# State-space scan with top-6 mixture of experts and routed rows

A Trainium2 kernel in raw Bass, and a series of changes to it. Each change is traced through the code, then its result is given.

Five engine programs in one block run a block-wise state-space scan (`BLK` = 8 blocks of `SL` = 32 tiles) beside a routed expert layer, and every cross-engine order is a semaphore count. The vector engine computes `slot`, gpsimd scatters 96 row tiles from `XN` into `xg_d`, and the sync engine loads them with the expert weights for 80 pairs of two-layer matmuls whose results go to `yg_d`. In the second-to-last and last blocks and after them, gpsimd gathers those rows back into a ring of `RING` = 18 buffers. For each of 16 token tiles the tensor engine sums four gathered rows in PSUM and raises `rows_summed`, while the vector engine adds the other two and then that sum into `XN`, raising `comb` three times per tile. The projected scan output is added last and each tile is stored.

## The inputs

The reference program's inputs, by name, type and shape:

~~~text
L0_attn_x: float32 [2, 1024, 256]
L0_attn_norm_w: float32 [256]
L0_attn_norm_b: float32 [256]
L0_attn_x_proj_w: float32 [256, 256]
L0_attn_dt_proj_w: float32 [256, 128]
L0_attn_dt_proj_b: float32 [256]
L0_attn_A_log: float32 [256, 64]
L0_attn_D_param: float32 [256]
L0_attn_out_proj_w: float32 [256, 256]
L0_ffn_gate_w: float32 [64, 256]
L0_ffn_gate_bias: float32 [64]
L0_ffn_w_up_shared: float32 [256, 512]
L0_ffn_w_down_shared: float32 [512, 256]
L0_ffn_w1_experts: float32 [64, 256, 128]
L0_ffn_w2_experts: float32 [64, 128, 256]
~~~

## The kernel

This version passes the check below. Parts that the changes do not touch are left out, as marked.

~~~python
import numpy as np
import concourse.bass as bass
from concourse import mybir
from contextlib import ExitStack
P = 128
T = 2048
NBATCH = 2
L = T // NBATCH
D = 256
N = 64
RANK = 128
PERIOD = 64
EXPERTS, TOPK, GROUPS, TOPG = 64, 6, 8, 4
INTER, SHARED = 128, 512
SCALE = 2.5
EPS = 1e-5
BIG = 1e30
TT = T // P
BLK = 8
CH = D // BLK
PAIRS = CH // 2
SL = NBATCH * PAIRS
GRP = 8
PRE = 1
NPRE = PRE * SL
LATE = (BLK - 1) * SL + 7
COMB = 2
ON_PE = 4
EARLY = 16
MBUF = 3
NPAIR = 80
SLOTS = SL // 2 * (BLK - 1 - PRE)
REST = 14
FIRST = 2
DEFER = 0
NMT = 2 * NPAIR
NXT = NMT
DLEAD, GLEAD, ULEAD = 2, 4, 3
SUB = 4
NPK = 4
NGS = 4
GSLEAD = 8
YPART = {1: (0, 6), 3: (6, 11), 5: (11, 16)}
assert LATE == (BLK - 1) * SL + GSLEAD - 1 and NMT >= (T * TOPK + EXPERTS * (P - 1)) // P
PARTS = 3
ROWS = PARTS * 2 * SUB
RING = 18
def state_space_and_experts(nc, x, xprojT, dtT, vecs, A_l, outT, gateT, gbias, w_up, w_down, w_exp, out):
    f32, bf16 = mybir.dt.float32, mybir.dt.bfloat16
    i32, u32 = mybir.dt.int32, mybir.dt.uint32
    ALU, ACT, AX = mybir.AluOpType, mybir.ActivationFunctionType, mybir.AxisListType
    ctx = ExitStack()
    with ctx:
        def sb(name, shape, dt=f32):
            return ctx.enter_context(nc.sbuf_tensor(name, shape, dt))
        def sem(name):
            return ctx.enter_context(nc.semaphore(name))
        pk_d = nc.dram_tensor("pk_d", (NBATCH * D // (2 * SUB), P, 512), bf16, kind="Internal").ap()
        xg_d = nc.dram_tensor("xg_d", (NXT * P, D), f32, kind="Internal").ap()
        xs_d = nc.dram_tensor("xs_d", (T, D), f32, kind="Internal").ap()
        yg_d = nc.dram_tensor("yg_d", (NMT * P, D), f32, kind="Internal").ap()
        g_d = nc.dram_tensor("g_d", (D, NBATCH, L), f32, kind="Internal").ap()
        ys_d = nc.dram_tensor("ys_d", (D, NBATCH, L), f32, kind="Internal").ap()
        map_d = nc.dram_tensor("map_d", (2 * P, 1), u32, kind="Internal").ap()
        X = sb("X", [P, TT, D])
        XN = sb("XN", [P, TT, D])
        xnT = sb("xnT", [P, 2, T])
        vec = sb("vec", [P, 2, 4])
        wn = sb("wn", [P, TT, TOPK])
        slot = sb("slot", [P, TOPK, TT], i32)
        emap = sb("emap", [1, 2 * P], u32)
        ident = sb("ident", [P, P])
# ... lines 73 to 75 left out
        CB = sb("CB", [P, NBATCH, PERIOD, 32])
        H = sb("H", [P, 2 * GRP, L])
        U = sb("U", [P, 4, L])
        GS = sb("GS", [P, 2, L])
        PK = sb("PK", [P, NPK, 512], bf16)
        sel = sb("sel", [P, SUB, P], bf16)
        YS = sb("YS", [P, 2, P])
        XG = sb("XG", [P, MBUF, 2, D])
        WE = sb("WE", [P, MBUF, 2, 2 * INTER + D])
        W1 = WE[:, :, :, 0:2 * INTER].rearrange("p a u (k i) -> p a u k i", k=2)
        W2 = WE[:, :, :, 2 * INTER:]
        XT = sb("XT", [P, 2, 2, P])
        RL = sb("RL", [P, 2, P])
        AS = sb("AS", [P, 2, P])
        YO = sb("YO", [P, MBUF, 2, D])
        ps = ctx.enter_context(nc.psum_tensor("ps", [P, 8, 512], f32))
# ... lines 92 to 119 left out
        OH = [H[:, 8 + k // 2, k % 2 * 512:(k % 2 + 1) * 512].bitcast(bf16) for k in range(TOPK)]
# ... lines 121 to 166 left out
        dt_done = sem("dt_done")
        g_done = sem("g_done")
        first_t = sem("first_part_of_dt")
        first_g = sem("first_part_of_g")
        rest_t = sem("rest_of_dt")
        rest_g = sem("rest_of_g")
        second_t = sem("second_part_of_dt")
        second_g = sem("second_part_of_g")
        split_t = sem("split_of_dt")
        split_g = sem("split_of_g")
        xn2_ready = sem("xn2_ready")
        oh_sc = sem("oh_sc")
        wn_summed = sem("wn_summed")
        pos_ready = sem("pos_ready")
        parts_stored = sem("parts_stored")
        oh_ready = sem("oh_ready")
        prefix_mm = sem("prefix_mm")
        map_ready = sem("map_ready")
        map_stored = sem("map_stored")
        map_loaded = sem("map_loaded")
        slots_ready = sem("slots_ready")
        scattered = sem("scattered")
        chain = sem("chain")
        pchain = sem("pchain")
        aneg_ready = sem("aneg_ready")
        dt_bcast = sem("dt_bcast")
        g_bcast = sem("g_bcast")
        a_ready = sem("a_ready")
        g_used = sem("g_used")
        u_pool = sem("u_pool")
        scan_done = sem("scan_done")
        y_filled = sem("y_filled")
        y_evac = sem("y_evac")
        moe_T = sem("moe_T")
        moe_xT = sem("moe_xT")
        moe_L1 = sem("moe_L1")
        moe_relu = sem("moe_relu")
        moe_sq = sem("moe_sq")
        moe_L2 = sem("moe_L2")
        moe_out = sem("moe_out")
        dwo_ready = sem("dwo_ready")
        y_turned = sem("y_turned")
        up_mm = sem("up_mm")
# ... lines 210 to 212 left out
        fin_free = sem("fin_free")
        comb = sem("comb")
        scaled_ident = sem("scaled_ident")
        rows_summed = sem("rows_summed")
# ... lines 217 to 228 left out
        s_y = [sem(f"y_{k}_loaded") for k in ("first_half", "second_half", "last_block", "last_groups")]
        s_g = [sem(f"rows_gathered{b}") for b in range(RING)]
        s_os = [sem(f"out_stored{b}") for b in range(2)]
        def row(n):
            n %= RING
            return WE[:, n // 4, n % 4 // 2, n % 2 * D:(n % 2 + 1) * D] if n < 12 else XG[:, (n - 12) // 2, n % 2, :]
        def at_least_0(value):
            return max(value, 0) if isinstance(value, int) else value
        def vector_tile(i):
            return i < NPRE or i >= LATE or i % 4 == 3
        def on_gpsimd(it, c):
            return not vector_tile(it * SL + c) if isinstance(it, int) else c % 4 != 3
        def by_gpsimd(it, c):
            if isinstance(it, int):
                return sum(not vector_tile(i) for i in range(it * SL + c))
            return (it - PRE) * (SL // 4 * 3) + c // 4 * 3 + min(c % 4, 3)
        def by_vector(it, c):
            if isinstance(it, int):
                return sum(vector_tile(i) for i in range(it * SL + c))
            return NPRE + (it - PRE) * (SL // 4) + c // 4
# ... lines 249 to 256 left out
        def dma_slot(c):
            return c // 2 % NGS
        def act_slot(c):
            return c // 4 % 2
        def g_rows_dma(it, c):
            return on_gpsimd(it, c) and c % 2 == 0
        def g_copy_act(it, c):
            return on_gpsimd(it, c) and c % 4 == 1
        def two_g(it, c):
            return isinstance(it, int) and (it * SL + c < NPRE or it * SL + c >= LATE)
        def half_g(it, c):
            return not two_g(it, c) and not on_gpsimd(it, c)
        def a_tile(c):
            return ps[:, 2 * (c % 2):2 * (c % 2) + 2, :].rearrange("p a c -> p (a c)")
        def copy_step(i, k):
            return {(NPRE + 1, 0): 28, (NPRE + 1, 1): 29, (NPRE + 5, 0): 30}.get((i, k), i - 8 + 2 * k)
        def copies(it, s):
            n = it * SL + s if isinstance(it, int) else 3 * SL + s
            return [(k, i - n + s) for i in range(n, n + 10) for k in range(2)
                    if NPRE <= i < LATE and i % 4 == 1 and copy_step(i, k) == n]
        def beyond(it, c):
            return isinstance(it, int) and it * SL + c >= BLK * SL
        PAIR_SLOT = [n for n in range(FIRST, SLOTS - 2) if (n - FIRST) % REST != REST - 1][:NPAIR]
        assert len(PAIR_SLOT) == NPAIR
        def pair_in(n):
            return PAIR_SLOT.index(n) if n in PAIR_SLOT else None
        def pairs_until(n):
            return sum(a <= n for a in PAIR_SLOT)
        def rows_in(s):
            return [((s - COMB) // 2, ON_PE // 2 * (s % 2) + k) for k in range(ON_PE // 2)] if COMB <= s < COMB + 2 * TT else []
        def sums(t):
            return ps[:, 6, 0:D]
        def added(t, k):
            return 3 * t + k - ON_PE + 1
        block = ctx.enter_context(nc.Block())
        JOBS = ([(kind, 2 * g + h, who) for g in range(4) for kind, who in (("xn2T", "dve"), ("xnT", "act")) for h in range(2)]
# ... lines 293 to 297 left out
        JN = {(k, q): n for n, (k, q, _) in enumerate(JOBS)}
        def bank_user(n):
            return n - 8 if n < 36 else n - 4
        def job_bank(n):
            return n % 8 if n < 36 else n - 36
        assert JN["prefix", 0] == 32 and JN["dt", 4] == 36 and [job_bank(JN["B", q]) for q in (2, 3)] == [4, 5]
        SH_FIRST, SH_LAST = 12, 24
        def shared_bank(step):
            return 4 + step % 2 if step < SH_LAST else 6
        def evac_no(n):
            return sum(1 for _, _, c in JOBS[:n + 1] if c == JOBS[n][2])
        @block.sync
        def _(sp):
# ... lines 311 to 325 left out
            def store_zeros(first, last):
                for c in range(first, last):
                    sp.dma_start(zr[:, 8 * c:8 * c + 8, :], zeros).then_inc(zeros_stored, 16)
# ... lines 329 to 334 left out
            def load_rates(block_no, b):
                sp.dma_start(Acur[:, b, :], Aneg[:, bass.ds(block_no * PAIRS, PAIRS)]).then_inc(s_acur[b], 16)
# ... lines 337 to 384 left out
            def load_inputs(p):
                sp.dma_start(XG[:, p % MBUF, :, :],
                             xg_d[p * 2 * P:(p + 1) * 2 * P, :].rearrange("(u p) d -> p u d", p=P))\
                    .then_inc(s_mx[p % MBUF], 16)
            def experts_of(p):
                return [sp.value_load(emap[0:1, bass.ds(p * 2 + u, 1)], min_val=0, max_val=EXPERTS - 1)
                        for u in range(2)]
            def load_weights(es, p):
                for u in range(2):
                    sp.dma_start(WE[:, p % MBUF, u, :],
                                 w_exp[bass.ds(es[u], 1)].rearrange("e p n -> (e p) n")).then_inc(s_we[p % MBUF], 16)
            def store_group(F, blk, s):
                par = s // GRP % 2
                sp.wait_ge(y_evac, F + 1)
                b, half = (s // PAIRS), (s // GRP) % 2
                for d2 in range(2):
                    dst = ys_d.rearrange("(k w g q) b (r c) -> k w b q r g c", k=BLK, w=2, q=2, r=PERIOD)
                    dst = dst[bass.ds(blk, 1), half, b, d2].rearrange("k r g c -> (k r) g c")
                    src = YS[d2:P - 1 + d2:2, par, :].rearrange("r (g c) -> r g c", g=GRP)
                    sp.dma_start(dst, src).then_inc(s_ys[par], 16)
            def body(it, moe):
                for s in range(SL):
                    if it == 0 and s == 20:
                        sp.wait_ge(sh_copied, TT)
                        sp.dma_start(xs_d.rearrange("(k p) d -> p k d", p=P), X[:, :, :]).then_inc(xs_stored, 16)
                    if it == BLK - 2 and s == 0:
                        sp.dma_start(XN[:, :, :], xs_d.rearrange("(k p) d -> p k d", p=P)).then_inc(x_again, 16)
                    if it == PRE and s == 2 * FIRST - 4:
                        sp.wait_ge(scattered, 16 * TT * TOPK)
                        for p in range(MBUF):
                            load_inputs(p)
                            load_weights(experts_of(p), p)
                    if s % PAIRS == 0:
                        if not beyond(it, s + PAIRS):
                            sp.wait_ge(scan_done, it * SL + s)
                            load_rates(it + s // PAIRS, 1 - s // PAIRS)
                    if s % SUB == 0:
                        q = s // SUB + NPK - 1
                        if not beyond(it, q * SUB):
                            sp.wait_ge(dt_bcast, it * SL + (q - NPK + 1) * SUB + 1)
                            load_sub(it + q // (SL // SUB), q % (SL // SUB))
                    c = s + GSLEAD
                    if not beyond(it, c) and g_rows_dma(it, c):
                        n = by_gpsimd(it, c - 2 * NGS)
                        sp.wait_ge(xs_stored, 16)
                        if not isinstance(n, int) or it * SL + c - 2 * NGS >= NPRE:
                            sp.wait_ge(u_pool, n + 3)
                        load_g(it + c // SL, c % SL)
                    if s % GRP == GRP - 1:
                        F = it * 4 + s // GRP - 1
                        if not (isinstance(F, int) and F < 0):
                            ps_, pblk = ((s - GRP), it) if s >= GRP else (s - GRP + SL, it - 1)
                            store_group(F, pblk, ps_)
                    if it == BLK - 1 and s == 2 * GRP - 1:
                        sp.wait_ge(u_pool, by_gpsimd(BLK, 0) + 2)
                        for par in range(2):
                            sp.wait_ge(s_ys[par], 32 * ((BLK - 1) * 2))
                        sp.dma_start(yT[:, 0, :, :], ys_d[0:P, :, :]).then_inc(s_y[0], 16)
                        sp.dma_start(yT[0:P - CH, 1, :, :], ys_d[P:D - CH, :, :]).then_inc(s_y[1], 16)
                    if it == BLK - 1 and s == 26:
                        for par in range(2):
                            sp.wait_ge(s_ys[par], 32 * (BLK * 2 - 1))
                        sp.dma_start(yT[P - CH:, 1, 0, :], ys_d[D - CH:D, 0, :]).then_inc(s_y[2], 16)
                    if moe and s % 2 == 1:
                        n = (it - PRE) * (SL // 2) + s // 2
                        done, taken = pair_in(n - 2), pair_in(n)
                        if done is not None and done + MBUF < NPAIR:
                            es = experts_of(done + MBUF)
                            sp.wait_ge(moe_L2, done + 2)
                            load_weights(es, done + MBUF)
                        if taken is not None and taken + MBUF < NPAIR:
                            sp.wait_ge(moe_T, taken + 1)
                            load_inputs(taken + MBUF)
                        if done is not None:
                            sp.wait_ge(moe_out, done + 3)
                            sp.dma_start(yg_d[done * 2 * P:(done + 1) * 2 * P, :].rearrange("(u p) d -> p u d", p=P),
                                         YO[:, done % MBUF, :, :]).then_inc(s_mo[done % MBUF], 16)
# ... lines 462 to 471 left out
            for k in range(TT):
                sp.wait_ge(out_ready, k + 1)
                sp.dma_start(out[k * P:(k + 1) * P, :], XN[:, k, :]).then_inc(s_os[k % 2], 16)
            for par in range(2):
                sp.wait_ge(s_os[par], 16 * TT // 2)
# ... lines 477 to 481 left out
        def _(pool):
            nc.gpsimd.memset(CB[:, :, :, :], 0.0).then_inc(zero_set, 1)
            nc.gpsimd.memset(ident[:, :], 0.0).then_inc(pchain, 1)
            nc.gpsimd.memset(sel[:, :, :], 0.0).then_inc(pchain, 1)
            pool.wait_ge(pchain, 1)
            nc.gpsimd.affine_select(out=ident[:, :], in_=ident[:, :], compare_op=ALU.not_equal, fill=1.0,
                                    base=0, pattern=[[-1, P]], channel_multiplier=1).then_inc(consts, 1)
# ... lines 489 to 497 left out
                           allow_small_or_imprecise_dtypes=True).then_inc(consts, 1)
            nc.gpsimd.iota(pid, pattern=[[P, 2]], base=0, channel_multiplier=1,
                           allow_small_or_imprecise_dtypes=True).then_inc(consts, 1)
            pool.wait_ge(pchain, 4)
            tv = tri.rearrange("p (g h) -> p g h", g=GROUPS)
            nc.gpsimd.affine_select(out=tv, in_=tv, compare_op=ALU.is_gt, fill=0.0, base=0,
                                    pattern=[[1, GROUPS], [-1, GROUPS]], channel_multiplier=0)\
                .then_inc(consts, 1)
            nc.gpsimd.affine_select(out=ltri, in_=ltri, compare_op=ALU.is_gt, fill=0.0, base=0,
                                    pattern=[[1, P]], channel_multiplier=-1).then_inc(consts, 1)
            pool.wait_ge(consts, 6)
            for a in range(PARTS):
                for g in range(4):
                    pool.wait_ge(sel_ready, 4 * a + g)
                    v = sel[32 * g:32 * g + 32, :, :].rearrange("p j (h n) -> p j h n", h=2)
                    nc.gpsimd.affine_select(out=v, in_=v, compare_op=ALU.not_equal, fill=1.0, base=-2 * SUB * a,
                                            pattern=[[-2, SUB], [-1, 2], [0, N]], channel_multiplier=1)\
                        .then_inc(sel_ready, 1)
            pool.wait_ge(sel_ready, 4 * PARTS)
            def scatter(n):
                k, t = n // TT, n % TT
                pool.indirect_dma_start(xg_d, bass.IndirectOffsetOnAxis(ap=slot[:, k, t:t + 1].bitcast(u32), axis=0),
                                        XN[:, t, :], None).then_inc(scattered, 16)
            def body(it):
                for s in range(SL):
                    c = s + GLEAD
                    if not beyond(it, c) and on_gpsimd(it, c):
                        rows = gslot[dma_slot(c)] if g_rows_dma(it, c) else GS[:, act_slot(c), :]
                        if g_rows_dma(it, c):
                            pool.wait_ge(s_gs[dma_slot(c)], (by_dma(it, c) - dma_slot(c)) * 32 // NGS + 32)
                        else:
                            pool.wait_ge(g_copied, 2 * by_act(it, c) + 2)
                        pool.wait_ge(scan_done, it * SL + c - 3)
                        b = c // PAIRS % NBATCH
                        nc.gpsimd.tensor_tensor(U[:, c % 4, :], rows, B2[:, b * L:(b + 1) * L],
                                                ALU.mult).then_inc(u_pool, 1)
                    i = it * SL + c - NPRE
                    if 0 <= i < 4 * (DEFER // 3) and i % 4 != 2:
                        scatter(TT * TOPK - DEFER + i // 4 * 3 + min(i % 4, 2))
                    n = it * SL + c - (LATE - EARLY)
                    if n == 0:
                        for par in range(MBUF):
                            pool.wait_ge(s_mo[par], 16 + 16 * len(range(par, NPAIR, MBUF)))
                    if 0 <= n < EARLY:
                        gather(n)
            def gather(n):
                t, k = n // TOPK, n % TOPK
                if t >= 3 and k < ON_PE:
                    pool.wait_ge(rows_summed, t - 2)
                elif t >= 3:
                    pool.wait_ge(comb, added(t - 3, k))
                pool.indirect_dma_start(row(n), None, yg_d,
                                        bass.IndirectOffsetOnAxis(ap=slot[:, k, t:t + 1].bitcast(u32), axis=0))\
                    .then_inc(s_g[n % RING], 16)
            def weight(k):
                pool.wait_ge(oh_ready, TOPK)
                if k >= 2:
                    pool.wait_ge(wn_summed, k - 1)
                nc.gpsimd.tensor_tensor(weighted[k % 2], OH[k], sc, ALU.mult).then_inc(oh_sc, 1)
            for k in range(TOPK):
                weight(k)
            pool.wait_ge(slots_ready, 1)
            pool.wait_ge(zeros_stored, 16 * (NXT // 8 + 4))
            for n in range(TT * TOPK - DEFER):
                scatter(n)
            for it in range(PRE):
                body(it)
            for it in range(PRE, BLK - 1):
                body(it)
            body(BLK - 1)
            for n in range(EARLY, TT * TOPK):
                gather(n)
        @block.scalar
        def _(act):
            act.wait_ge(stats_ready, 1)
            nc.scalar.activation(rstd[:, :, :], rtmp[:, :, :], ACT.Sqrt).then_inc(sqrt_ready, 1)
            for t in range(TT):
                act.wait_ge(xn_ready, t + 1)
                nc.scalar.activation(XN2[:, t, :], XN[:, t, :], ACT.Copy, scale=rstd[:, 1, t:t + 1]).then_inc(xn2_ready, 1)
            for q in range(8):
                act.wait_ge(job_done, JN["xnT", q] + 1)
# ... lines 579 to 590 left out
            def exp_of(q):
                act.wait_ge(z_ready, q + 1)
                nc.scalar.activation(e_t[q], e_t[q], ACT.Exp).then_inc(exp_ready, 1)
# ... lines 594 to 691 left out
            def body(it, moe):
                for s in range(SL):
                    if not beyond(it, s + DLEAD):
                        decay(it, s + DLEAD)
                    if it == 0 and s % 2 == 1 and SH_LAST + s // 2 < 2 * TT:
                        shared_steps(SH_LAST + s // 2, SH_LAST + s // 2 + 1)
                    i = s // 2
                    n = (it - PRE) * (SL // 2) + i
                    done, middle, taken = ((pair_in(n - k) if moe and s % 2 == 0 else None) for k in (2, 1, 0))
                    if done is not None:
                        outputs(done)
                    if middle is not None:
                        m = middle + 1
                        act.wait_ge(moe_L1, m)
                        nc.scalar.activation(RL[:, :, :], ps[:, 4, 0:2 * P].rearrange("p (u t) -> p u t", u=2), ACT.Relu)\
                            .then_inc(moe_relu, 1)
                        act.wait_ge(moe_relu, m)
                        act.wait_ge(moe_L2, m)
                        nc.scalar.activation(AS[:, :, :], RL[:, :, :], ACT.Square).then_inc(moe_sq, 1)
                    if taken is not None:
                        act.wait_ge(moe_T, taken + 1)
                        nc.scalar.copy(XT[:, :, :, :].rearrange("p u k t -> p (u k t)"), ps[:, 6, :]).then_inc(moe_xT, 1)
                    for k, c in copies(it, s):
                        act.wait_ge(ga_bcast, 2 * by_act(it, c) + k + 1)
                        if k == 0 and not (isinstance(it, int) and it * SL + c - 8 < NPRE):
                            act.wait_ge(u_pool, by_gpsimd(it, c - 8) + 3)
                        nc.scalar.copy(GS[:, act_slot(c), 512 * k:512 * k + 512], ps[:, 5, :]).then_inc(g_copied, 1)
                    if it == BLK - 1 and s in (20, 21):
                        if s == 20:
                            act.wait_ge(s_y[0], 16)
                        turn(0, s - 20, 0, PERIOD // 4)
                    if it == BLK - 1 and s == SL - 1:
                        act.wait_ge(s_y[1], 16)
                        act.wait_ge(s_y[2], 16)
                        turn(1, 0, 0, PERIOD // 4)
                    if it == BLK - 1:
                        for t, k in rows_in(s + 1):
                            scale_ident(t * ON_PE + k)
                    if s % GRP == 5:
                        evac_group(it * 4 + s // GRP - 1, (s // GRP - 1) % 2)
# ... lines 732 to 741 left out
            body(BLK - 1, False)
            for t, k in rows_in(SL + 1):
                scale_ident(t * ON_PE + k)
            evac_group(BLK * 4 - 1, 1)
# ... lines 746 to 749 left out
        def _(dve):
            count = [0]
            def link(ins):
                count[0] += 1
                ins.then_inc(chain, 1)
                dve.wait_ge(chain, count[0])
            V = nc.vector
# ... lines 757 to 764 left out
            link(ins)
            link(V.tensor_scalar(rtmp[:, 0, :], mv[:, :, 1], EPS, None, ALU.add))
            link(V.reciprocal(nwt[:, 0, :], rtmp[:, 0, :]))
            link(V.tensor_tensor(nwt[:, 0, :], nwt[:, 0, :], mv[:, :, 1], ALU.mult))
            V.tensor_scalar(rtmp[:, 1, :], nwt[:, 0, :], EPS, None, ALU.add).then_inc(stats_ready, 1)
            dve.wait_ge(sqrt_ready, 1)
            link(V.reciprocal(rstd[:, :, :], rstd[:, :, :]))
# ... lines 772 to 785 left out
            def steps_of_two(h):
                two = (2 * h, 2 * h + 1)
                for q in two:
# ... lines 789 to 791 left out
                    for c in range(2):
                        n = JN["dt", 2 * q + c]
                        dve.wait_ge(job_done, n + 1)
                        V.tensor_scalar(z_t[q][:, 512 * c:512 * c + 512], ps[:, job_bank(n), :], vec[:, h, 2:3], None, ALU.add)\
                            .then_inc(dve_evac, 1)
                    dve.wait_ge(dve_evac, evac_no(n))
                    V.scalar_tensor_tensor(e_t[q], z_t[q], -1.0, z_t[q], ALU.mult, ALU.min).then_inc(z_ready, 1)
                for q in two:
                    b = q % 2
                    dve.wait_ge(exp_ready, q + 1)
                    if q >= 2:
                        dve.wait_ge(second_g, q - 1)
                    link(V.tensor_scalar(u_t[b], e_t[q], 1.0, None, ALU.add))
                    link(V.scalar_tensor_tensor(u_t[b], u_t[b], -1.0, e_t[q], ALU.add, ALU.subtract))
                for q in two:
# ... lines 807 to 836 left out
            g1, g2, g3, gs, pen = (small[:, 128 * n:128 * n + 128] for n in range(5))
            link(V.tensor_scalar(sc, sc, 1.0, None, ALU.add))
            link(V.reciprocal(sc, sc))
            dve.wait_ge(first_t, 2)
            dve.wait_ge(second_t, 2)
            link(V.tensor_tensor(t64(scb), t64(sc), bias_b.unsqueeze(1).broadcast_to((P, TT, EXPERTS)), ALU.add))
            dve.wait_ge(a_exp, 1)
            V.tensor_scalar(Aneg[:, 0:P], Aneg[:, 0:P], -1.0, None, ALU.mult).then_inc(aneg_ready, 1)
            V.memset(Aneg[:, P:], 0.0).then_inc(aneg_ready, 1)
            bc8 = lambda a: a.unsqueeze(2).broadcast_to((P, P, 8))
# ... lines 847 to 864 left out
            link(V.tensor_scalar(pen, g2, TOPG - 0.5, BIG, ALU.is_lt, ALU.mult))
            link(V.tensor_scalar(pen, pen, -BIG, None, ALU.add))
            link(V.tensor_tensor(t8(scb), t8(scb), bc8(pen), ALU.add))
            top = g1.rearrange("p (t e) -> p t e", e=8)
# ... lines 869 to 879 left out
            dve.wait_ge(g_stored, 16 * 2)
            for k in range(TOPK):
                V.tensor_tensor(t64(OH[k]), iob, idf[:, :, k:k + 1].broadcast_to((P, TT, EXPERTS)),
                                ALU.is_equal).then_inc(oh_ready, 1)
            for k in range(TOPK):
                dve.wait_ge(oh_sc, k + 1)
                V.tensor_reduce(wn[:, :, k], t64(weighted[k % 2]), AX.X, ALU.add).then_inc(wn_summed, 1)
            dve.wait_ge(wn_summed, TOPK)
            wsum = small[:, 640:656]
            link(V.tensor_reduce(wsum, wn[:, :, :], AX.X, ALU.add))
            link(V.tensor_scalar(wsum, wsum, 1e-20, None, ALU.add))
            link(V.reciprocal(wsum, wsum))
            link(V.tensor_scalar(wsum, wsum, SCALE, None, ALU.mult))
            link(V.tensor_tensor(wn[:, :, :], wn[:, :, :], wsum.unsqueeze(2).broadcast_to((P, TT, TOPK)), ALU.mult))
            dve.wait_ge(act_evac, evac_no(JN["prefix", 3]))
            run = t64(rb)
# ... lines 896 to 903 left out
            V.memset(one, 1.0)
            link(V.tensor_scalar(nt, run[:, TT - 1, :], float(P - 1), None, ALU.add))
            link(V.tensor_copy(nti, nt))
            link(V.tensor_scalar(nti, nti, 7, None, ALU.logical_shift_right))
            link(V.tensor_copy(nt, nti))
            link(V.tensor_tensor_scan(incl, one, nt, 0.0, ALU.mult, ALU.add))
            link(V.tensor_tensor(nt, incl, nt, ALU.subtract))
            link(V.tensor_scalar(nt, nt, float(P), None, ALU.mult))
            V.tensor_tensor(t64(pos), t64(pos), nt.unsqueeze(1).broadcast_to((P, TT, EXPERTS)), ALU.add).then_inc(pos_ready, 1)
            for c in range(2):
                link(V.tensor_scalar(one, incl, pid[:, c:c + 1], None, ALU.is_le))
                link(V.tensor_reduce(small[:, 810 + c:811 + c], one, AX.X, ALU.add))
            link(V.tensor_scalar(small[:, 810:812], small[:, 810:812], float(EXPERTS - 1), None, ALU.min))
            V.tensor_copy(mapv[:, :], small[:, 810:812]).then_inc(map_ready, 1)
            dve.wait_ge(pos_ready, 1)
            def summed(k, src):
                return V.tensor_reduce(rc[:, 256 + 16 * k:272 + 16 * k], t64(src), AX.X, ALU.add)
            for k in range(TOPK):
                link(V.tensor_tensor(weighted[k % 2], OH[k], pos, ALU.mult))
                link(summed(k, weighted[k % 2]))
            V.tensor_copy(slot[:, :, :], rc[:, 256:256 + 96].rearrange("p (k t) -> p k t", k=TOPK))\
                .then_inc(slots_ready, 1)
            dve.wait_ge(zeros_stored, 16 * (NXT // 8 + 4))
# ... lines 927 to 963 left out
            def body(it, moe):
                for s in range(SL):
                    scan(it, s)
                    if not beyond(it, s + 1) and half_g(it, s + 1):
                        product(it, s + 1, 1)
                    if not beyond(it, s + ULEAD) and not on_gpsimd(it, s + ULEAD):
                        product(it, s + ULEAD, 0)
                    if it == BLK - 1:
                        two_of_a_row_block(s)
            def combine(t, k):
                n = t * TOPK + k
                dve.wait_ge(s_g[n % RING], 16 * (n // RING + 1))
                if t == 0 and k == ON_PE:
                    dve.wait_ge(x_again, 16)
                else:
                    dve.wait_ge(comb, added(t, k) - 1)
                V.scalar_tensor_tensor(XN[:, t, :], row(n), wn[:, t, k:k + 1], XN[:, t, :], ALU.mult, ALU.add)\
                    .then_inc(comb, 1)
            def two_of_a_row_block(s):
                t = (s - COMB) // 2
                if COMB <= s < COMB + 2 * TT:
                    if t and s % 2 == 0:
                        add_sum(t - 1)
                    combine(t, ON_PE + s % 2)
            def add_sum(t):
                dve.wait_ge(rows_summed, t + 1)
                dve.wait_ge(comb, 3 * t + 2)
                V.tensor_tensor(XN[:, t, :], sums(t), XN[:, t, :], ALU.add).then_inc(comb, 1)
            for c in range(ULEAD):
                if c == 2:
                    dve.wait_ge(second_t, 3)
                product(0, c, 0)
            dve.wait_ge(first_t, 3)
            for it in range(PRE):
                body(it, False)
            for it in range(PRE, BLK - 1):
                body(it, True)
            body(BLK - 1, False)
            for s in (SL, SL + 1):
                two_of_a_row_block(s)
            add_sum(TT - 1)
            dve.wait_ge(comb, 3 * TT)
            for t in range(TT):
                dve.wait_ge(fin_mm, t + 1)
                V.tensor_tensor(XN[:, t, :], ps[:, t % 7, 0:D], XN[:, t, :], ALU.add)\
                    .then_inc(out_ready, 1)
        @block.tensor
        def _(pe):
            mm = nc.tensor.matmul
            def shared_step(s):
                q, i = s // 8, s % 8
                o = ps[:, shared_bank(s), :]
                if s > SH_LAST:
                    if i <= 4:
                        pe.wait_ge(up_sq, 4 * q + i)
                    else:
                        pe.wait_ge(sh_copied, 4 * q + i - 4)
                elif i < 2:
                    pe.wait_ge(sh_copied, at_least_0(4 * q - 2 + i + 1))
                elif i < 6:
                    pe.wait_ge(up_sq, 4 * q + i - 1)
                else:
                    pe.wait_ge(sh_copied, 4 * q + i - 5)
                if i < 4:
                    for k in range(2):
                        ins = nc.tensor.matmul(o, wup[:, k, i * P:(i + 1) * P], xnT[:, k, 512 * q:512 * q + 512],
                                               start=(k == 0), stop=(k == 1))
                    ins.then_inc(up_mm, 1)
                else:
                    pe.wait_ge(up_sq, 4 * q + 4)
                    for k in range(4):
                        nc.tensor.matmul(o[:, 0:D], hid[k][:, (i - 4) * P:(i - 3) * P], wdn[:, k, :],
                                         start=(k == 0), stop=False)
                    t = 4 * q + i - 4
                    pe.wait_ge(dwo_ready, 2)
                    for h in range(2):
                        nc.tensor.matmul(o[:, 0:D], xnT[:, h, t * P:(t + 1) * P], dwo[:, h, :], start=False, stop=False)
                    ins = nc.tensor.matmul(o[:, 0:D], ident[:, :], X[:, t, :], start=False, stop=True)
                    ins.then_inc(sh_mm, 1)
            for n, (kind, q, _) in enumerate(JOBS):
# ... lines 1044 to 1054 left out
                if kind in ("xnT", "xn2T"):
                    if n == 0:
                        pe.wait_ge(consts, 1)
                    src = XN if kind == "xnT" else XN2
                    h, g4 = q % 2, q // 2
                    pe.wait_ge(xn_ready if kind == "xnT" else xn2_ready, 4 * g4 + 4)
# ... lines 1061 to 1087 left out
                else:
                    if q == 0:
                        pe.wait_ge(oh_ready, TOPK)
                        pe.wait_ge(consts, 6)
                    for k in range(TOPK):
                        ins = mm(bank, ltri if q < 2 else onesb, OH[k][:, 512 * (q % 2):512 * (q % 2) + 512],
                                 start=(k == 0), stop=(k == TOPK - 1))
                ins.then_inc(job_done, 1)
            for s in range(SH_FIRST, SH_LAST):
# ... lines 1097 to 1112 left out
            def parts_for(it, c):
                q = c // SUB
                pe.wait_ge(s_pk[q % NPK], (it * (SL // SUB // NPK) + q // NPK + 1) * 16)
            def spread(g, c, bank):
                return mm(ps[:, bank, :], sel[32 * g:32 * g + ROWS, c % SUB, :],
                          PK[32 * g:32 * g + ROWS, c // SUB % NPK, :], start=True, stop=True)
# ... lines 1119 to 1123 left out
            def bcast_g(it, c, k):
                v = by_vector(it, c)
                parts_for(it, c)
                if two_g(it, c):
                    pe.wait_ge(g_used, 2 * v)
                    if it * SL + c >= LATE:
                        pe.wait_ge(moe_relu, NPAIR)
                        pe.wait_ge(g_copied, 2 * by_act(BLK, 0))
                    spread(2, c, 4)
                    spread(3, c, 5).then_inc(g_bcast, 2)
                else:
                    pe.wait_ge(g_used, 2 * v + k)
                    spread(2 + k, c, 4).then_inc(g_bcast, 1)
            def bcast_ga(it, c, k):
                a = by_act(it, c)
                parts_for(it, c)
                if isinstance(it, int) and it * SL + c == NPRE + 1:
                    pe.wait_ge(g_used, 2 * NPRE)
                if k or not isinstance(a, int) or a:
                    pe.wait_ge(g_copied, 2 * a + k)
                spread(2 + k, c, 5).then_inc(ga_bcast, 1)
            def body(it, moe):
                for s in range(SL):
                    i = s // 2
                    n = (it - PRE) * (SL // 2) + i
                    done, middle, taken = ((pair_in(n - k) if moe and s % 2 == 0 else None) for k in (2, 1, 0))
                    if not beyond(it, s + DLEAD):
                        bcast_dt(it, s + DLEAD)
                    for k, c in ((1, s + 2), (0, s + GLEAD)):
                        if not beyond(it, c) and half_g(it, c):
                            if moe and pairs_until(n - 1):
                                pe.wait_ge(moe_relu, pairs_until(n - 1))
                            elif isinstance(it, int) and it == BLK - 1:
                                pe.wait_ge(moe_relu, NPAIR)
                            bcast_g(it, c, k)
                    if s % 2 == 1:
                        for k, c in copies(it, s):
                            bcast_ga(it, c, k)
                    if done is not None:
                        second_layer(done, pairs_until(n - 1))
                    if middle is not None:
                        c = s + 3 - s % 4
                        pe.wait_ge(g_used, 2 * by_vector(it, c) + 1 + s % 4 // 2)
                        pe.wait_ge(moe_xT, middle + 1)
                        pe.wait_ge(s_we[middle % MBUF], middle // MBUF * 32 + 32)
                        for u in range(2):
                            for k in range(2):
                                ins = mm(ps[:, 4, u * P:(u + 1) * P], W1[:, middle % MBUF, u, k, :], XT[:, u, k, :],
                                         start=(k == 0), stop=(k == 1))
                        ins.then_inc(moe_L1, 1)
                    if taken is not None:
                        pe.wait_ge(s_mx[taken % MBUF], taken // MBUF * 16 + 16)
                        pe.wait_ge(moe_out, pairs_until(n - 2) + 2)
                        for k in range(4):
                            ins = nc.tensor.transpose(ps[:, 6, k * P:(k + 1) * P],
                                                      XG[:, taken % MBUF, k // 2, k % 2 * P:(k % 2 + 1) * P], ident[:, :])
                        ins.then_inc(moe_T, 1)
                    F = it * 4 + s // GRP - 1
                    if not (isinstance(F, int) and F < 0) and s % GRP in YPART:
                        y_rows(F, (s // GRP * GRP - GRP) % SL, *YPART[s % GRP])
                    if not beyond(it, s + GLEAD) and two_g(it, s + GLEAD):
                        bcast_g(it, s + GLEAD, 0)
                    if it == 0 and s % 2 == 0 and SH_LAST + s // 2 < 2 * TT:
                        shared_step(SH_LAST + s // 2)
                    if it == BLK - 1:
                        for t, k in rows_in(s):
                            add_row(t, k)
                    if s % 2 == 0:
                        for k, c in copies(it, s):
                            bcast_ga(it, c, k)
            def add_row(t, k):
                n = t * TOPK + k
                if n == 0:
                    pe.wait_ge(moe_out, NPAIR + 2)
                if t and k == 0:
                    pe.wait_ge(comb, 3 * t)
                pe.wait_ge(scaled_ident, t * ON_PE + k + 1)
                pe.wait_ge(s_g[n % RING], 16 * (n // RING + 1))
                ins = mm(sums(t), scaled[(t * ON_PE + k) % len(scaled)], row(n), start=(k == 0), stop=(k == ON_PE - 1))
                if k == ON_PE - 1:
                    ins.then_inc(rows_summed, 1)
            def second_layer(p, copied):
                pe.wait_ge(moe_sq, p + 1)
                pe.wait_ge(moe_xT, copied)
                for u in range(2):
                    ins = mm(ps[:, 6, u * D:(u + 1) * D], AS[:, u, :], W2[:, p % MBUF, u, :], start=True, stop=True)
                ins.then_inc(moe_L2, 1)
            pe.wait_ge(sel_ready, 12)
# ... lines 1212 to 1221 left out
            def project(t, h):
                return mm(ps[:, t % 7, 0:D], xnT[:, h, t * P:(t + 1) * P], wo[:, h, :], start=(h == 0), stop=(h == 1))
            for s in (SL, SL + 1):
                for t, k in rows_in(s):
                    add_row(t, k)
            y_rows(BLK * 4 - 1, SL - GRP, 0, 16)
            pe.wait_ge(g_used, 2 * by_vector(BLK, 0))
# ... lines 1229 to 1231 left out
            for t in range(TT // 2):
                pe.wait_ge(out_ready, at_least_0(t - 6))
                if t == 6:
                    pe.wait_ge(comb, 3 * TT)
                project(t, 0)
                project(t, 1).then_inc(fin_mm, 1)
# ... lines 1238 to 1246 left out
def kernel(**inputs):
# ... lines 1248 to 1252 left out
    def rows(m):
        return m.reshape(2, P, -1).transpose(1, 0, 2)
# ... lines 1255 to 1270 left out
    args = [nc.dram_tensor(k, v.shape, mybir.dt.from_np(v.dtype), kind="ExternalInput").ap() for k, v in arrays.items()]
    args.append(nc.dram_tensor("out_dram", (T, D), mybir.dt.float32, kind="ExternalOutput").ap())
# ... lines 1273 to 1276 left out
~~~

## The check

Each version is built for the chip and then run in the instruction-level simulator with its race detector on. The run must end, and the outputs must be finite and agree with the reference within bounds. A version can fail by a data race (a PSUM bank conflict among them), a semaphore race, a deadlock, NaN or inf, wrong values, a read of memory that it has not written, or a refusal by the build. The simulator fills memory that was never written with NaN and refuses most reads of bytes that still belong to an earlier tile.

## Change 1, to the kernel above

~~~diff
--- before.py
+++ after.py
@@ -999,10 +999,7 @@
             for it in range(PRE, BLK - 1):
                 body(it, True)
             body(BLK - 1, False)
-            for s in (SL, SL + 1):
-                two_of_a_row_block(s)
-            add_sum(TT - 1)
-            dve.wait_ge(comb, 3 * TT)
+            dve.wait_ge(comb, TT * TOPK)
             for t in range(TT):
                 dve.wait_ge(fin_mm, t + 1)
                 V.tensor_tensor(XN[:, t, :], ps[:, t % 7, 0:D], XN[:, t, :], ALU.add)\
@@ -1185,9 +1182,6 @@
                         bcast_g(it, s + GLEAD, 0)
                     if it == 0 and s % 2 == 0 and SH_LAST + s // 2 < 2 * TT:
                         shared_step(SH_LAST + s // 2)
-                    if it == BLK - 1:
-                        for t, k in rows_in(s):
-                            add_row(t, k)
                     if s % 2 == 0:
                         for k, c in copies(it, s):
                             bcast_ga(it, c, k)
~~~

The change removes the in-loop `add_row` calls on the tensor engine and the vector engine's closing `two_of_a_row_block` and `add_sum` calls, and makes its last `comb` wait `TT * TOPK`. Two things are to be checked: whether the remaining `combine` and `add_sum` calls raise `comb` to every count awaited, and whether the remaining `add_row` calls raise `rows_summed` as far as `add_sum` and `gather` require.

`SL` is 32, so `two_of_a_row_block` now runs only for `s` up to 31. Steps 2 to 31 give 30 `combine` calls (t = 0 to 14), and the even steps 4 to 30 give `add_sum(0)` to `add_sum(13)`, 14 calls. `comb` can reach 44, while the closing `dve.wait_ge(comb, TT * TOPK)` asks for 96. That wait cannot be met, but it stands after `body(BLK - 1, False)`, and the vector queue stops before it.

The remaining `add_row` calls come from `for s in (SL, SL + 1)`, where `rows_in` yields only t = 15. They raise `rows_summed` once, after the tensor engine's whole last block. At step 4 of that block the vector engine runs `add_sum(0)`, which waits for `rows_summed` 1 with `comb` at 2. `add_row(15, 0)` waits for `comb` 45, which needs calls behind `add_sum(0)`. Gpsimd also stops: gather 18 (t = 3, k = 0) awaits `rows_summed` 1, so the rows of t = 15 are never gathered. The circle is closed and the kernel deadlocks.

Verdict: it deadlocks.

Result: the version deadlocked.

~~~text
DeadlockException: Deadlock detected!
simulate(): machine quiescent with 43 timeline(s) still parked — deadlock:
  core 0 I-13786: parked on DeviceAcquire { device: Engine { engine: PE, component: WAIT_STAGE }, role: OTHER, parts: DeviceParts { mask: 65535, mode: 0 } }
  core 0 I-13786: parked on SemWait { wait: SyncWait { sync_type: semaphore, id: 161, ant_name: Some("scan_done"), wait_mode: sem_ge_imm, wait_value: Some(230), wait_reg: None }, receive_overhead_ns: 29 }
  core 0 I-13787: parked on DeviceAcquire { device: Engine { engine: PE, component: WAIT_STAGE }, role: OTHER, parts: DeviceParts { mask: 65535, mode: 0 } }
  core 0 I-13788: parked on DeviceAcquire { device: Engine { engine: PE, component: WAIT_STAGE }, role: OTHER, parts: DeviceParts { mask: 65535, mode: 0 } }
[cut]
~~~

## Change 2, to the kernel above

~~~diff
--- before.py
+++ after.py
@@ -27,6 +27,7 @@
 COMB = 2
 ON_PE = 4
 EARLY = 16
+IN_FLIGHT = 2
 MBUF = 3
 NPAIR = 80
 SLOTS = SL // 2 * (BLK - 1 - PRE)
@@ -185,7 +186,7 @@
         map_stored = sem("map_stored")
         map_loaded = sem("map_loaded")
         slots_ready = sem("slots_ready")
-        scattered = sem("scattered")
+        scattered = [sem(f"scattered{b}") for b in range(IN_FLIGHT)]
         chain = sem("chain")
         pchain = sem("pchain")
         aneg_ready = sem("aneg_ready")
@@ -410,7 +411,8 @@
                     if it == BLK - 2 and s == 0:
                         sp.dma_start(XN[:, :, :], xs_d.rearrange("(k p) d -> p k d", p=P)).then_inc(x_again, 16)
                     if it == PRE and s == 2 * FIRST - 4:
-                        sp.wait_ge(scattered, 16 * TT * TOPK)
+                        for b in range(IN_FLIGHT):
+                            sp.wait_ge(scattered[b], 16 * TT * TOPK // IN_FLIGHT)
                         for p in range(MBUF):
                             load_inputs(p)
                             load_weights(experts_of(p), p)
@@ -516,8 +518,10 @@
             pool.wait_ge(sel_ready, 4 * PARTS)
             def scatter(n):
                 k, t = n // TT, n % TT
+                if n >= IN_FLIGHT:
+                    pool.wait_ge(scattered[n % IN_FLIGHT], 16 * (n // IN_FLIGHT))
                 pool.indirect_dma_start(xg_d, bass.IndirectOffsetOnAxis(ap=slot[:, k, t:t + 1].bitcast(u32), axis=0),
-                                        XN[:, t, :], None).then_inc(scattered, 16)
+                                        XN[:, t, :], None).then_inc(scattered[n % IN_FLIGHT], 16)
             def body(it):
                 for s in range(SL):
                     c = s + GLEAD
~~~

The change replaces the semaphore `scattered` with a list of `IN_FLIGHT` semaphores used in turn, makes `scatter` wait on its own entry before issuing, and makes the sync engine wait on every entry. Two things are to be checked: whether the sync engine's waits cover all `TT * TOPK` scatters before `load_inputs` reads `xg_d`, and whether each count awaited in `scatter` comes only from earlier scatters on that entry.

`TT * TOPK` is 96 and `DEFER` is 0, so the loop `for n in range(TT * TOPK - DEFER)` issues all 96 scatters, and the guard in gpsimd's `body` admits none. Entry `n % IN_FLIGHT` takes 48 of them, 768 increments. The sync engine waits for `16 * TT * TOPK // IN_FLIGHT` = 768 on both entries at `it == PRE`, `s == 0`, ahead of its first `load_inputs`. Each total needs every engine's share of all 48 scatters, so `xg_d` is complete when read. The later reload of `XN` from `xs_d` follows on the same sync program, so it cannot overwrite a scatter's source.

Before scatter `n`, the scatters issued on its entry are `n - 2`, `n - 4` and so on, `n // 2` in number, with `16 * (n // 2)` increments between them. The wait asks for exactly that sum. For `n = 2` it is 16, and scatter 0 alone feeds `scattered[0]`, since scatter 1 uses the other entry. Only full landing reaches the count, and nothing but issued transfers is needed to reach it.

Verdict: it passes the check.

Result: the version passed the check.

## Change 3, on top of change 2

~~~diff
--- before.py
+++ after.py
@@ -550,6 +550,9 @@
                     pool.wait_ge(rows_summed, t - 2)
                 elif t >= 3:
                     pool.wait_ge(comb, added(t - 3, k))
+                if n >= IN_FLIGHT:
+                    landed = n - IN_FLIGHT
+                    pool.wait_ge(s_g[landed % RING], 16 * (landed // RING + 1))
                 pool.indirect_dma_start(row(n), None, yg_d,
                                         bass.IndirectOffsetOnAxis(ap=slot[:, k, t:t + 1].bitcast(u32), axis=0))\
                     .then_inc(s_g[n % RING], 16)
~~~

The change makes `gather(n)` wait, from `n = IN_FLIGHT` on, for the `s_g` count of gather `n - IN_FLIGHT` before issuing its own transfer. Two things are to be checked: whether `16 * (landed // RING + 1)` on `s_g[landed % RING]` is reached exactly when that gather has landed, and whether the added waits in `body` on gpsimd depend on nothing that needs a later gpsimd instruction.

`RING` is 18, and gather `m` adds 16 to `s_g[m % RING]`. When gather `n` is about to be issued, the gathers already issued on the entry of `landed = n - 2` are `landed`, `landed - 18` and so on, `landed // RING + 1` in number. The wait asks for 16 times that number, which is everything issued there, so partial completions cannot stand in for one another. The next gather on the entry is `n + 16`, later in the same queue. For `n = 20` the wait is `s_g[0]` at 32, fed by gathers 0 and 18, and gather 36 is not yet issued.

`LATE` is 231, so gpsimd's `body` issues gathers 0 to 15, one per step from `it = 6`, `s = 19` to `it = 7`, `s = 2`. Their t is at most 2, so neither `rows_summed` nor `comb` is awaited there. Each added wait needs only a transfer issued two gathers earlier, and the Trainium skill's DMA page says that DMA engines do not wait on semaphores. That transfer lands without any later gpsimd instruction, so the `u_pool` products are delayed but not blocked.

Verdict: it passes the check.

Result: the version passed the check.
